# A change to a kernel

A Trainium2 kernel in Tile for eight cores. Each change is traced through the code before it is run; then its result is given, and at the end why.

## The inputs

From the reference program:

~~~python
kernel_name = 'mk_adj_resnorm_d4_adj_r2_5aefa1'
~~~

The reference program's inputs, by name, type and shape, before any split over the cores:

~~~text
x: bfloat16 [64, 128, 256]
adj: bfloat16 [64, 128, 128]
L0_gnn_W1: bfloat16 [512, 256]
L0_gnn_b1: bfloat16 [512]
L0_gnn_gamma: bfloat16 [512]
L0_gnn_beta: bfloat16 [512]
L0_gnn_W2: bfloat16 [256, 512]
L0_gnn_b2: bfloat16 [256]
L1_gnn_W_qk: bfloat16 [128, 256]
L1_gnn_W_v: bfloat16 [256, 256]
L2_gnn_Wv: bfloat16 [256, 256]
L2_gnn_bv: bfloat16 [256]
L2_gnn_aw: bfloat16 [512, 1]
L2_gnn_ab: bfloat16 [1]
L2_gnn_Wk: bfloat16 [3, 256, 256]
L2_gnn_bk: bfloat16 [3, 256]
L3_gnn_w: bfloat16 [256, 256]
L3_gnn_a: bfloat16 [256]
~~~

## The kernel

This version passes the check below. Lines that stand in the diff are not repeated here, as marked.

~~~python
import concourse.bass as bass
import concourse.tile as tile
from concourse import mybir
from concourse.libnrt import (
    PhysicalAddress,
    get_dma_mask_from_physical,
    logical_to_physical_core_id,
)
from concourse.masks import make_identity
from concourse.replica_groups import CoreAddress
BF = mybir.dt.bfloat16
F16 = mybir.dt.float16
F32 = mybir.dt.float32
ALU = mybir.AluOpType
ACT = mybir.ActivationFunctionType
AX = mybir.AxisListType
EIGHT = ("core_a", "core_b", "hbm")
NG = 8
PAIRS = 4
D = 256
EPS = 1e-5
def input_shard_spec():
    return {"x": (EIGHT, None, None), "adj": (EIGHT, None, None)}
def _route_to_rank0(arm):
    node = arm.pa.node_id
    base = arm.logical - arm.logical % 8
    me = arm.pa.phys
    peer = logical_to_physical_core_id(base, node)
    addr = CoreAddress.from_physical(peer)
    return addr.pnc, addr.rid, get_dma_mask_from_physical(me, peer)
def kernel(tc, ins, outs):
    nc = tc.nc
    out = outs[0]
    V, S, G, T = nc.vector, nc.scalar, nc.gpsimd, nc.tensor
    import contextlib
    with contextlib.ExitStack() as st:
        cpool = st.enter_context(tc.sbuf_pool(name="const", bufs=1))
        gpool = st.enter_context(tc.sbuf_pool(name="graphs", bufs=1))
        wk = st.enter_context(tc.sbuf_pool(name="work", bufs=4))
        sm = st.enter_context(tc.sbuf_pool(name="small", bufs=8))
        ps = st.enter_context(tc.psum_pool(name="ps", bufs=8))
        def bank(shape, dt=F32):
            return ps.tile(shape, dt, tag="ps", name="ps")
        adj = gpool.tile([128, NG, 128], BF, name="adj")
        x = gpool.tile([128, NG, D], BF, name="x")
        adj_d = ins["adj"][:, :, :].rearrange("g c e -> c g e")
        x_d = ins["x"][:, :, :].rearrange("g c d -> c g d")
        w1 = cpool.tile([128, 4, 256], BF, name="w1")
# ... lines 49 to 164 stand in the diff
            for i, b in enumerate(blocks):
# ... lines 166 to 210 stand in the diff
            for j, m in enumerate((wv2, w3)):
                transpose_into(vT[:, j, :, :].rearrange("p a b -> p (a b)"),
                               [m[:, k, o * 128:(o + 1) * 128] for o in range(2) for k in range(2)], idb, BF, scopy)
            yield
            for j in range(3):
                pu = bank([128, 2, 128])
                for k in range(2):
# ... lines 218 to 260 stand in the diff
                for i in range(2):
                    T.transpose(p[:, k, i, :], src[:, i, k * 128:(k + 1) * 128], idh[:])
            t = wk.tile([128, 2, 2, 128], F16, name=name)
            scopy(t[:].rearrange("p a b c -> p (a b c)"), p[:].rearrange("p a b c -> p (a b c)"))
            return t
        def layers(pr_):
# ... lines 267 to 319 stand in the diff
            qk = wk.tile([128, 2, 128], F16, name="qk")
            b = bank([128, 512])
            for i in range(2):
                for k in range(2):
                    T.matmul(b[:, i * 128:(i + 1) * 128], lhsT=xT[:, k, i, :], rhs=wqkv[:, k, 0:128],
                             start=k == 0, stop=k == 1)
            scopy(flat(qk[:]), b[:, 0:256])
            yield
# ... lines 328 to 376 stand in the diff
            S.activation(flat(e2[:]), b[:, 0:256], ACT.Exp, bias=cb[:, 1:2], scale=0.2)
            y2 = wk.tile([128, 2, 256], F16, name="y2")
            yp = bank([128, 2, 256])
            for i in range(2):
                for k in range(2):
                    T.matmul(yp[:, i, :], lhsT=xT[:, k, i, :], rhs=wkk[:, 2, k, :], start=k == 0, stop=k == 1)
            yield
            V.tensor_tensor(e1[:], e1[:], e2[:], op=ALU.max)
            al = wk.tile([128, 2, 128], BF, name="al")
            V.tensor_tensor(al[:], e1[:], adjT[:, gs, :], op=ALU.mult)
            scopy(y2[:], yp[:])
            yield
# ... lines 389 to 401 stand in the diff
            y1 = wk.tile([128, 2, 256], F16, name="y1")
            yp = bank([128, 2, 256])
            for i in range(2):
                for k in range(2):
                    T.matmul(yp[:, i, :], lhsT=xT[:, k, i, :], rhs=wkk[:, 1, k, :], start=k == 0, stop=False)
                T.matmul(yp[:, i, :], lhsT=tr[:, i, :], rhs=y2[:, i, :], start=False, stop=True)
            scopy(y1[:], yp[:])
# ... lines 409 to 433 stand in the diff
            e2 = wk.tile([128, 2, 128], BF, name="e2")
            S.activation(e1[:], th[:], ACT.Exp, scale=8.0)
            S.activation(e2[:], th[:], ACT.Exp, scale=0.8)
            xw = wk.tile([128, 2, 256], F16, name="xw")
# ... lines 438 to 444 stand in the diff
            V.tensor_tensor(al[:], e1[:], adjT[:, gs, :], op=ALU.mult)
            scopy(xw[:], yp[:])
            yield
            z = wk.tile([128, 2, 256], F16, name="z")
# ... lines 449 to 468 stand in the diff
            try:
                next(gen)
# ... lines 471 to 498 stand in the diff
~~~

## The check

Each version is built for the chip and then run in the instruction-level simulator with its race detector on. The run must end, and the outputs must be finite and agree with the reference within bounds. A version can fail by a data race, a semaphore race, a deadlock, NaN or inf, wrong values, a read of memory that it has not written, or a refusal by the build. The simulator fills memory that was never written with NaN and refuses most reads of bytes that still belong to an earlier tile. Tile gives a tile its slot at its first write; tiles of one tag take their slots in the order in which the code first writes them, while other ready work may be reordered; a deadlock over slots is found when the kernel is built.

## Change 1, to the kernel above

~~~diff
--- before.py
+++ after.py
@@ -49,116 +49,109 @@
         w2 = cpool.tile([128, 2, 512], BF, name="w2")
         gcol = cpool.tile([128, 4], BF, name="gcol")
         bcol = cpool.tile([128, 4], BF, name="bcol")
+        b1c = cpool.tile([128, 4], BF, name="b1c")
+        b2bc = cpool.tile([128, 256], BF, name="b2bc")
         wqk = cpool.tile([128, 256], BF, name="wqk")
         wv1 = cpool.tile([128, 2, 256], BF, name="wv1")
         wv2 = cpool.tile([128, 2, 256], BF, name="wv2")
         bvc = cpool.tile([128, 2], BF, name="bvc")
         awc = cpool.tile([128, 4], BF, name="awc")
-        ab = cpool.tile([1, 1], BF, name="ab")
+        ab = cpool.tile([128, 1], BF, name="ab")
         wkk = cpool.tile([128, 3, 2, 256], BF, name="wkk")
-        bk = cpool.tile([3, 256], BF, name="bk")
+        bk = cpool.tile([128, 256], BF, name="bk")
         w3 = cpool.tile([128, 2, 256], BF, name="w3")
         a3c = cpool.tile([128, 2], BF, name="a3c")
-        b1 = cpool.tile([1, 512], BF, name="b1")
-        bias2 = cpool.tile([2, 256], F16, name="bias2")
-        b2s = cpool.tile([2, 256], BF, name="b2s")
         def col(name, n):
             ap = ins[name][:] if len(ins[name].shape) == 1 else ins[name][:, :].rearrange("a b -> (a b)")
             return ap.rearrange("(k p) -> p k", p=128)
-        nc.sync.dma_start(out=adj[:, 0:4, :], in_=adj_d[:, 0:4, :])
-        nc.scalar.dma_start(out=adj[:, 4:8, :], in_=adj_d[:, 4:8, :])
-        nc.sync.dma_start(out=x[:, 0:4, :], in_=x_d[:, 0:4, :])
-        nc.scalar.dma_start(out=w1[:], in_=ins["L0_gnn_W1"][:, :].rearrange("(k p) d -> p k d", p=128))
-        nc.sync.dma_start(out=b1[:], in_=ins["L0_gnn_b1"][:].rearrange("(o n) -> o n", o=1))
+        def row(name, n):
+            return ins[name][:].rearrange("(o n) -> o n", o=1).broadcast_to((128, n))
+        for q in range(PAIRS):
+            (nc.sync, nc.scalar)[q % 2].dma_start(out=adj[:, 2 * q:2 * q + 2, :], in_=adj_d[:, 2 * q:2 * q + 2, :])
+            if q == 1:
+                nc.sync.dma_start(out=x[:, 0:2, :], in_=x_d[:, 0:2, :])
+                nc.scalar.dma_start(out=w1[:], in_=ins["L0_gnn_W1"][:, :].rearrange("(k p) d -> p k d", p=128))
         nc.sync.dma_start(out=w2[:], in_=ins["L0_gnn_W2"][:, :].rearrange("(k p) h -> p k h", p=128))
-        nc.sync.dma_start(out=x[:, 4:8, :], in_=x_d[:, 4:8, :])
+        nc.sync.dma_start(out=b1c[:], in_=col("L0_gnn_b1", 512))
         nc.sync.dma_start(out=gcol[:], in_=col("L0_gnn_gamma", 512))
         nc.sync.dma_start(out=bcol[:], in_=col("L0_gnn_beta", 512))
-        nc.sync.dma_start(out=b2s[:], in_=ins["L0_gnn_b2"][:].rearrange("(o n) -> o n", o=1).broadcast_to((2, 256)))
+        nc.sync.dma_start(out=b2bc[:], in_=row("L0_gnn_b2", 256))
+        nc.sync.dma_start(out=x[:, 2:4, :], in_=x_d[:, 2:4, :])
         nc.sync.dma_start(out=wqk[:], in_=ins["L1_gnn_W_qk"][:, :])
         nc.sync.dma_start(out=wv1[:], in_=ins["L1_gnn_W_v"][:, :].rearrange("(k p) d -> p k d", p=128))
+        nc.sync.dma_start(out=x[:, 4:8, :], in_=x_d[:, 4:8, :])
         nc.sync.dma_start(out=wv2[:], in_=ins["L2_gnn_Wv"][:, :].rearrange("(k p) d -> p k d", p=128))
         nc.sync.dma_start(out=awc[:], in_=col("L2_gnn_aw", 512))
         nc.sync.dma_start(out=bvc[:], in_=col("L2_gnn_bv", 256))
-        nc.sync.dma_start(out=ab[:], in_=ins["L2_gnn_ab"][:].rearrange("(o n) -> o n", o=1))
-        nc.sync.dma_start(out=wkk[:], in_=ins["L2_gnn_Wk"][:, :, :].rearrange("l (k p) o -> p l k o", p=128))
-        nc.sync.dma_start(out=bk[:], in_=ins["L2_gnn_bk"][:, :])
+        nc.sync.dma_start(out=ab[:], in_=row("L2_gnn_ab", 1))
         nc.sync.dma_start(out=w3[:], in_=ins["L3_gnn_w"][:, :].rearrange("(k p) o -> p k o", p=128))
         nc.sync.dma_start(out=a3c[:], in_=col("L3_gnn_a", 256))
+        nc.sync.dma_start(out=wkk[:], in_=ins["L2_gnn_Wk"][:, :, :].rearrange("l (k p) o -> p l k o", p=128))
+        V.memset(bk[:], 0.0)
+        nc.sync.dma_start(out=bk[0:3, :], in_=ins["L2_gnn_bk"][:, :])
+        psp = nc.sync.partition_id()
         idb = cpool.tile([128, 128], BF, name="idb")
         idh = cpool.tile([128, 128], F16, name="idh")
         idf = cpool.tile([128, 128], F32, name="idf")
-        id2 = cpool.tile([128, 128], BF, name="id2")
+        id2 = cpool.tile([128, 128], F16, name="id2")
         ones = cpool.tile([128, 128], BF, name="ones")
         onesf = cpool.tile([128, 128], F32, name="onesf")
         mhalf = cpool.tile([128, 8], F32, name="mhalf")
-        rowl = gpool.tile([2, NG * 128], F16, name="rowl")
         make_identity(nc, idf[:])
         V.tensor_copy(idb[:], idf[:])
         V.tensor_copy(idh[:], idf[:])
         V.tensor_scalar(id2[:], idf[:], 2.0, None, op0=ALU.mult)
-        G.memset(ones[:], 1.0)
-        G.memset(onesf[:], 1.0)
-        G.memset(mhalf[:], -0.5)
-        G.memset(rowl[:], 1.0)
+        V.memset(ones[:], 1.0)
+        V.memset(onesf[:], 1.0)
+        V.memset(mhalf[:], -0.5)
         def flat(t):
             return t.rearrange("p a b -> p (a b)")
         def scopy(o, i):
             S.copy(o, i)
+        def spread(c):
+            return c.broadcast_to((128, 128))
         vcopy = V.tensor_copy
         adjT = gpool.tile([128, NG, 128], BF, name="adjT")
         hT = gpool.tile([128, NG, 128], BF, name="hT")
         hN = gpool.tile([128, NG, 128], BF, name="hN")
         pT = gpool.tile([128, NG, 128], BF, name="pT")
-        bd = gpool.tile([128, 2, NG], F32, name="bd")
         ra = gpool.tile([128, NG], F32, name="ra")
         def adjacency(q):
-            gs = slice(4 * q, 4 * q + 4)
-            pa = bank([128, 4, 128], BF)
-            for i in range(4):
-                T.transpose(pa[:, i, :], adj[:, 4 * q + i, :], idb[:])
+            gs = slice(2 * q, 2 * q + 2)
+            pa = bank([128, 2, 128], BF)
+            for i in range(2):
+                T.transpose(pa[:, i, :], adj[:, 2 * q + i, :], idb[:])
             V.tensor_scalar(hN[:, gs, :], adj[:, gs, :], 0.0, None, op0=ALU.not_equal)
             V.tensor_scalar(hT[:, gs, :], pa[:], 0.0, None, op0=ALU.not_equal)
             scopy(adjT[:, gs, :], pa[:])
             yield
-            pd = bank([128, 3, 4])
-            for i in range(4):
-                g = 4 * q + i
-                T.matmul(pd[:, 0, i:i + 1], lhsT=hN[:, g, :], rhs=ones[:, 0:1], start=True, stop=True)
-                T.matmul(pd[:, 1, i:i + 1], lhsT=hT[:, g, :], rhs=adjT[:, g, 0:1], start=True, stop=True)
-                T.matmul(pd[:, 2, i:i + 1], lhsT=adjT[:, g, :], rhs=ones[:, 0:1], start=True, stop=True)
-            gt = sm.tile([128, 2, 4], F32, name="gt")
-            sf = sm.tile([128, 2, 4], F32, name="sf")
-            V.tensor_scalar(sf[:], pd[:, 0:2, :], 1e-37, None, op0=ALU.max)
-            V.tensor_scalar(gt[:], pd[:, 0:2, :], 0.0, None, op0=ALU.is_gt)
+            pd = bank([128, 512])
+            pdv = pd[:, 256:262].rearrange("p (a b) -> p a b", a=3)
+            for i in range(2):
+                g = 2 * q + i
+                T.matmul(pd[:, 256 + i:257 + i], lhsT=hN[:, g, :], rhs=ones[:, 0:1], start=True, stop=True)
+                T.matmul(pd[:, 258 + i:259 + i], lhsT=hT[:, g, :], rhs=adjT[:, g, 0:1], start=True, stop=True)
+                T.matmul(pd[:, 260 + i:261 + i], lhsT=adjT[:, g, :], rhs=ones[:, 0:1], start=True, stop=True)
+            yield
+            gt = sm.tile([128, 2, 2], F32, name="gt")
+            sf = sm.tile([128, 2, 2], F32, name="sf")
+            bd = sm.tile([128, 2, 2], F32, name="bd")
+            V.tensor_scalar(sf[:], pdv[:, 0:2, :], 1e-37, None, op0=ALU.max)
+            V.tensor_scalar(gt[:], pdv[:, 0:2, :], 0.0, None, op0=ALU.is_gt)
             V.reciprocal(sf[:], sf[:])
-            V.tensor_tensor(bd[:, :, gs], sf[:], gt[:], op=ALU.mult)
-            scopy(ra[:, gs], pd[:, 2, :])
-            yield
-            hd = wk.tile([128, 4, 128], BF, name="hd", bufs=2)
-            for i in range(4):
-                g = 4 * q + i
-                V.tensor_scalar(hd[:, i, :], hN[:, g, :], bd[:, 1, g:g + 1], None, op0=ALU.mult)
-            ph = bank([128, 4, 128], BF)
-            for i in range(4):
-                T.transpose(ph[:, i, :], hd[:, i, :], idb[:])
-            yield
-            hb = wk.tile([128, 4, 128], BF, name="hb", bufs=2)
-            for i in range(4):
-                g = 4 * q + i
-                if i % 2:
-                    S.activation(hb[:, i, :], ph[:, i, :], ACT.Copy, scale=bd[:, 0, g:g + 1])
-                else:
-                    V.tensor_scalar(hb[:, i, :], ph[:, i, :], bd[:, 0, g:g + 1], None, op0=ALU.mult)
-            pp = bank([128, 4, 128])
-            for i in range(4):
-                T.matmul(pp[:, i, :], lhsT=hT[:, 4 * q + i, :], rhs=hb[:, i, :], start=True, stop=True)
-            yield
-            scopy(pT[:, gs, :], pp[:])
-            yield
-            pr = bank([1, 512])
-            T.matmul(pr[:], lhsT=ones[:, 0:1], rhs=flat(pT[:, gs, :]), start=True, stop=True)
-            scopy(rowl[0:1, 512 * q:512 * q + 512], pr[:])
+            V.tensor_tensor(bd[:], sf[:], gt[:], op=ALU.mult)
+            scopy(ra[:, gs], pdv[:, 2, :])
+            yield
+            for i in range(2):
+                T.matmul(pd[:, 128 * i:128 * i + 128], lhsT=spread(bd[:, 1, i:i + 1]), rhs=idf[:], start=True, stop=True)
+            hb = wk.tile([128, 2, 128], BF, name="hb", bufs=2)
+            for i in range(2):
+                V.scalar_tensor_tensor(hb[:, i, :], hT[:, 2 * q + i, :], bd[:, 0, i:i + 1], pd[:, 128 * i:128 * i + 128],
+                                       op0=ALU.mult, op1=ALU.mult)
+            yield
+            for i in range(2):
+                T.matmul(pd[:, 256 + 128 * i:384 + 128 * i], lhsT=hT[:, 2 * q + i, :], rhs=hb[:, i, :], start=True, stop=True)
+            scopy(flat(pT[:, gs, :]), pd[:, 256:512])
             yield
         def transpose_into(dst, blocks, ident, dt, copy):
             p = bank([128, len(blocks), 128], dt)
@@ -166,45 +159,61 @@
                 T.transpose(p[:, i, :], b, ident[:])
             copy(dst, flat(p[:]))
         w1T = cpool.tile([128, 2, 512], BF, name="w1T")
-        w2T = cpool.tile([128, 4, 256], F16, name="w2T")
+        w2T = cpool.tile([128, 4, 257], F16, name="w2T")
         w2r = cpool.tile([128, 4, 256], BF, name="w2r")
         w2g = cpool.tile([128, 4, 256], F16, name="w2g")
+        wb = cpool.tile([128, 256], F16, name="wb")
+        b1f = cpool.tile([128, 4], F32, name="b1f")
         wqkv = cpool.tile([128, 2, 384], BF, name="wqkv")
         ub = cpool.tile([128, 3, 2, 128], F16, name="ub")
         cb = cpool.tile([128, 2], F32, name="cb")
+        w3c = cpool.tile([128, 2, 256], F16, name="w3c")
+        xb = gpool.tile([128, NG, D], F16, name="xb")
         def weights1():
+            vcopy(b1f[:], b1c[:])
+            G.tensor_scalar(b2h[:], b2bc[:], 0.5, 0.0, op0=ALU.mult, op1=ALU.add)
             for k in range(2):
                 transpose_into(w1T[:, k, :], [w1[:, h, k * 128:(k + 1) * 128] for h in range(4)], idb, BF,
                                (scopy, vcopy)[k])
             yield
         def weights2():
+            G.tensor_copy(bvb[:], bcol[:].unsqueeze(2).to_broadcast((128, 4, 128)))
             for j in range(2):
                 transpose_into(flat(w2r[:, 2 * j:2 * j + 2, :]),
                                [w2[:, k, h * 128:(h + 1) * 128] for h in (2 * j, 2 * j + 1) for k in range(2)],
-                               idb, BF, vcopy)
+                               idb, BF, scopy)
             gf = cpool.tile([128, 4], F32, name="gf")
             vcopy(gf[:], gcol[:])
             yield
-            pb = bank([1, 256])
-            for h in range(4):
-                T.matmul(pb[:], lhsT=bcol[:, h:h + 1], rhs=w2r[:, h, :], start=h == 0, stop=h == 3)
-            vcopy(bias2[:], b2s[:])
-            vcopy(bias2[0:1, :], pb[:])
-            onh = cpool.tile([128, 128], F16, name="onh")
-            G.memset(onh[:], 1.0 / 512)
-            pm = bank([128, 256])
+            pm = bank([128, 2, 256])
             for h in range(4):
                 V.tensor_scalar(w2g[:, h, :], w2r[:, h, :], gf[:, h:h + 1], None, op0=ALU.mult)
-                T.matmul(pm[:], lhsT=onh[:], rhs=w2g[:, h, :], start=h == 0, stop=h == 3)
-            yield
+                T.matmul(pm[:, 0, :], lhsT=onh[:], rhs=w2g[:, h, :], start=h == 0, stop=h == 3)
             for h in range(4):
-                V.tensor_tensor(w2T[:, h, :], pm[:], w2g[:, h, :], op=ALU.subtract)
-            yield
+                T.matmul(pm[:, 1, :], lhsT=bvb[:, h, :], rhs=w2r[:, h, :], start=h == 0, stop=h == 3)
+            yield
+            for h in range(4):
+                V.tensor_tensor(w2T[:, h, 0:256], w2g[:, h, :], pm[:, 0, :], op=ALU.subtract)
+            scopy(wb[:], pm[:, 1, :])
+            yield
+        onh = cpool.tile([128, 128], F16, name="onh")
+        V.memset(onh[:], 1.0 / 512)
+        V.memset(w2T[:, :, 256:257], 1.0)
+        b2h = cpool.tile([128, 256], BF, name="b2h")
+        bvb = cpool.tile([128, 4, 128], BF, name="bvb")
         def weights3():
-            for k in range(2):
-                transpose_into(wqkv[:, k, :],
-                               [wqk[:, k * 128:(k + 1) * 128]] + [wv1[:, o, k * 128:(k + 1) * 128] for o in range(2)],
-                               idb, BF, scopy)
+            sv = sm.tile([128, 2], F32, name="sv")
+            wvr = cpool.tile([128, 2, 256], F32, name="wvr")
+            for k in range(2):
+                p = bank([128, 3, 128], BF)
+                for j, b in enumerate([wqk[:, k * 128:(k + 1) * 128]] + [wv1[:, o, k * 128:(k + 1) * 128] for o in range(2)]):
+                    T.transpose(p[:, j, :], b, idb[:])
+                scopy(wqkv[:, k, 0:128], p[:, 0, :])
+                S.activation(wvr[:, k, :], flat(p[:, 1:3, :]), ACT.Copy, accum_out=sv[:, k:k + 1])
+            yield
+            V.tensor_scalar(sv[:], sv[:], 1.0 / 256, None, op0=ALU.mult)
+            for k in range(2):
+                V.tensor_scalar(wqkv[:, k, 128:384], wvr[:, k, :], sv[:, k:k + 1], None, op0=ALU.subtract)
             yield
         def weights4():
             vT = cpool.tile([128, 2, 2, 256], BF, name="vT")
@@ -218,43 +227,35 @@
                     for o in range(2):
                         v = (awc[:, o:o + 1], awc[:, 2 + o:3 + o], a3c[:, o:o + 1])[j]
                         T.matmul(pu[:, k, :], lhsT=vT[:, j // 2, o, k * 128:(k + 1) * 128],
-                                 rhs=v.broadcast_to((128, 128)) if False else vbc[j][:, o, :], start=o == 0, stop=o == 1)
+                                 rhs=spread(v), start=o == 0, stop=o == 1)
                 scopy(ub[:, j, :, :], pu[:])
             pc = bank([128, 1])
             n = 0
             for o in range(2):
                 for j in range(2):
-                    T.matmul(pc[:], lhsT=vbc[3][:, o, :], rhs=awc[:, 2 * j + o:2 * j + o + 1], start=n == 0, stop=False)
+                    T.matmul(pc[:], lhsT=spread(bvc[:, o:o + 1]), rhs=awc[:, 2 * j + o:2 * j + o + 1],
+                             start=n == 0, stop=n == 3)
                     n += 1
-            T.matmul(pc[:], lhsT=ones[0:1, :], rhs=ab[:], start=False, stop=True)
-            vcopy(cb[:, 0:1], pc[:])
-            V.tensor_scalar(cb[:, 1:2], pc[:], 0.2, None, op0=ALU.mult)
-            yield
-        vbc = [cpool.tile([128, 2, 128], BF, name="vbc%d" % j) for j in range(4)]
-        def weights4a():
-            for j, (t, o0) in enumerate(((awc, 0), (awc, 2), (a3c, 0), (bvc, 0))):
-                for o in range(2):
-                    G.tensor_copy(vbc[j][:, o, :], t[:, o0 + o:o0 + o + 1].to_broadcast((128, 128)))
+            V.tensor_tensor(cb[:, 0:1], pc[:], ab[:], op=ALU.add)
+            V.tensor_scalar(cb[:, 1:2], cb[:, 0:1], 0.2, None, op0=ALU.mult)
+            yield
+            s3 = sm.tile([128, 2], F32, name="s3")
+            V.reduce_sum(s3[:], w3[:], axis=AX.X)
+            V.tensor_scalar(s3[:], s3[:], 1.0 / 256, None, op0=ALU.mult)
+            for k in range(2):
+                V.tensor_scalar(w3c[:, k, :], w3[:, k, :], s3[:, k:k + 1], None, op0=ALU.subtract)
             yield
         fin = gpool.tile([128, NG, D], BF, name="fin")
-        def pow_rstd(var, name="rstd"):
-            t = sm.tile([128, 2], F32, name="ve")
-            r = sm.tile([128, 2], F32, name=name)
-            G.tensor_scalar(t[:], var, EPS, None, op0=ALU.add)
-            G.tensor_tensor(r[:], t[:], mhalf[:, 0:2], op=ALU.pow)
+        def power(v):
+            r = sm.tile([128, 2], F32, name="rstd")
+            G.tensor_tensor(r[:], v, mhalf[:, 0:2], op=ALU.pow)
             return r
-        def layer_norm(dst, z):
-            bs = sm.tile([128, 2, 6], F32, name="bs")
-            mv = sm.tile([128, 2, 2], F32, name="mv")
-            for i in range(2):
-                V.bn_stats(bs[:, i, :], z[:, i, :])
-            for i in range(2):
-                V.bn_aggr(mv[:, i, :], bs[:, i, :])
-            r = pow_rstd(mv[:, :, 1])
-            yield
-            for i in range(2):
-                V.tensor_scalar(dst[:, i, :], z[:, i, :], mv[:, i, 0:1], r[:, i:i + 1],
-                                op0=ALU.subtract, op1=ALU.mult)
+        def mean_square(z):
+            sq = wk.tile([128, 2, 256], BF, name="sq", bufs=2)
+            ss = sm.tile([128, 2], F32, name="ss")
+            for i in range(2):
+                S.activation(sq[:, i, :], z[:, i, :], ACT.Square, scale=0.0625, accum_out=ss[:, i:i + 1])
+            return ss
         def transposed(src, name):
             p = bank([128, 2, 2, 128], F16)
             for k in range(2):
@@ -267,53 +268,66 @@
             g0 = 2 * pr_
             gs = slice(g0, g0 + 2)
             p = bank([128, 2, 2, 128])
-            for i in range(2):
-                for k in range(2):
-                    T.matmul(p[:, i, k, :], lhsT=x[:, g0 + i, k * 128:(k + 1) * 128], rhs=pT[:, g0 + i, :],
+            for k in range(2):
+                for i in range(2):
+                    T.matmul(p[:, k, i, :], lhsT=x[:, g0 + i, k * 128:(k + 1) * 128], rhs=pT[:, g0 + i, :],
                              start=True, stop=True)
-            pxT = wk.tile([128, 2, 2, 128], BF, name="pxT")
-            scopy(pxT[:], p[:])
-            yield
-            r = wk.tile([128, 2, 512], F16, name="r")
-            s1 = sm.tile([128, 2], F32, name="s1")
-            s2 = sm.tile([128, 2], F32, name="s2")
-            rsq = wk.tile([128, 512], BF, name="rsq", bufs=2)
-            for i in range(2):
-                p = bank([128, 512])
-                T.matmul(p[:], lhsT=ones[0:1, :], rhs=b1[:], start=True, stop=False)
-                for k in range(2):
-                    T.matmul(p[:], lhsT=pxT[:, i, k, :], rhs=w1T[:, k, :], start=False, stop=k == 1)
-                S.activation(r[:, i, :], p[:], ACT.Relu, accum_out=s1[:, i:i + 1])
-                S.activation(rsq[:], r[:, i, :], ACT.Square, accum_out=s2[:, i:i + 1])
+            pxT = wk.tile([128, 2, 256], BF, name="pxT")
+            scopy(flat(pxT[:]), p[:].rearrange("p a b c -> p (a b c)"))
+            for i in range(2):
+                G.tensor_tensor(xb[:, g0 + i, :], x[:, g0 + i, :], b2h[:], op=ALU.add)
+            yield
+            rT = wk.tile([128, 4, 256], F16, name="rT", bufs=2)
+            rq = wk.tile([128, 4, 256], BF, name="rq", bufs=2)
+            for hh in range(2):
+                p = bank([128, 2, 256])
+                for j in range(2):
+                    h = 2 * hh + j
+                    for k in range(2):
+                        T.matmul(p[:, j, :], lhsT=w1T[:, k, h * 128:(h + 1) * 128], rhs=pxT[:, k, :],
+                                 start=k == 0, stop=k == 1)
+                S.activation(rT[:, 2 * hh, :], p[:, 0, :], ACT.Relu, bias=b1f[:, 2 * hh:2 * hh + 1])
+                V.tensor_scalar(rT[:, 2 * hh + 1, :], p[:, 1, :], b1f[:, 2 * hh + 1:2 * hh + 2], 0.0, op0=ALU.add, op1=ALU.max)
+                V.tensor_tensor(rq[:, 2 * hh:2 * hh + 2, :], rT[:, 2 * hh:2 * hh + 2, :], rT[:, 2 * hh:2 * hh + 2, :], op=ALU.mult)
+                yield
+            rw = [bank([128, 512]) for i in range(2)]
+            st_ = sm.tile([128, 2, 2], F32, name="st")
+            for i in range(2):
+                for h in range(4):
+                    T.matmul(rw[i][:, 0:257], lhsT=rT[:, h, i * 128:(i + 1) * 128], rhs=w2T[:, h, :], start=h == 0, stop=h == 3)
+                for h in range(4):
+                    T.matmul(rw[i][:, 257:258], lhsT=rq[:, h, i * 128:(i + 1) * 128], rhs=ones[:, 0:1], start=h == 0, stop=h == 3)
+                V.tensor_scalar(st_[:, :, i], rw[i][:, 256:258], 1.0 / 512, None, op0=ALU.mult)
             yield
             vr = sm.tile([128, 2], F32, name="vr")
-            V.scalar_tensor_tensor(vr[:], s1[:], -1.0 / (512 * 512), s1[:], op0=ALU.mult, op1=ALU.mult)
-            V.scalar_tensor_tensor(vr[:], s2[:], 1.0 / 512, vr[:], op0=ALU.mult, op1=ALU.add)
-            rs = pow_rstd(vr[:])
-            yield
-            p2 = wk.tile([128, 2, 128], BF, name="p2")
-            for i in range(2):
-                V.tensor_scalar(p2[:, i, :], pT[:, g0 + i, :], rs[:, i:i + 1], None, op0=ALU.mult)
-            phTs = []
-            for i in range(2):
-                p = bank([128, 4, 128])
-                for h in range(4):
-                    T.matmul(p[:, h, :], lhsT=r[:, i, h * 128:(h + 1) * 128], rhs=p2[:, i, :], start=True, stop=True)
-                phT = wk.tile([128, 4, 128], F16, name="phT", bufs=8)
-                S.mul(phT[:], p[:], -1.0)
-                phTs.append(phT)
-            yield
+            V.scalar_tensor_tensor(vr[:], st_[:, 0, :], -1.0, st_[:, 0, :], op0=ALU.mult, op1=ALU.mult)
+            V.scalar_tensor_tensor(vr[:], st_[:, 1, :], EPS, vr[:], op0=ALU.add, op1=ALU.add)
+            rs = power(vr[:])
+            yield
+            t = wk.tile([128, 2, 256], F16, name="t")
+            for i in range(2):
+                V.scalar_tensor_tensor(t[:, i, :], rw[i][:, 0:256], rs[:, i:i + 1], wb[:], op0=ALU.mult, op1=ALU.add)
+            yield
+            zp = bank([128, 2, 256])
+            for i in range(2):
+                T.matmul(zp[:, i, :], lhsT=id2[:], rhs=xb[:, g0 + i, :], start=True, stop=False)
+                T.matmul(zp[:, i, :], lhsT=pT[:, g0 + i, :], rhs=t[:, i, :], start=False, stop=True)
             z = wk.tile([128, 2, 256], F16, name="z")
-            zp = bank([128, 2, 256])
-            for i in range(2):
-                T.matmul(zp[:, i, :], lhsT=id2[:], rhs=x[:, g0 + i, :], start=True, stop=False)
-                T.matmul(zp[:, i, :], lhsT=rowl[:, (g0 + i) * 128:(g0 + i + 1) * 128], rhs=bias2[:], start=False, stop=False)
-                for h in range(4):
-                    T.matmul(zp[:, i, :], lhsT=phTs[i][:, h, :], rhs=w2T[:, h, :], start=False, stop=h == 3)
             scopy(z[:], zp[:])
             yield
+            bs = sm.tile([128, 2, 6], F32, name="bs")
+            mv = sm.tile([128, 2, 2], F32, name="mv")
+            for i in range(2):
+                V.bn_stats(bs[:, i, :], z[:, i, :])
+            for i in range(2):
+                V.bn_aggr(mv[:, i, :], bs[:, i, :])
+            vr = sm.tile([128, 2], F32, name="vr")
+            V.tensor_scalar(vr[:], mv[:, :, 1], EPS, None, op0=ALU.add)
+            r = power(vr[:])
+            yield
             x1 = wk.tile([128, 2, 256], F16, name="x1")
-            yield from layer_norm(x1, z)
+            for i in range(2):
+                V.tensor_scalar(x1[:, i, :], z[:, i, :], mv[:, i, 0:1], r[:, i:i + 1], op0=ALU.subtract, op1=ALU.mult)
             yield
             xT = transposed(x1, "x1T")
             yield
@@ -328,49 +342,52 @@
             for i in range(2):
                 T.matmul(b[:, 256 + 64 * i:320 + 64 * i], lhsT=adjT[:, g0 + i, :], rhs=qk[:, i, 64:128],
                          start=True, stop=True)
-            qa = wk.tile([128, 2, 64], F32, name="qa")
+            qa = wk.tile([128, 2, 64], F32, name="qa", bufs=2)
             ww = sm.tile([128, 2], F32, name="ww")
-            V.tensor_tensor(qa[:], b[:, 256:384].rearrange("p (a b) -> p a b", a=2), qk[:, :, 0:64], op=ALU.mult)
-            V.reduce_sum(ww[:], qa[:], axis=AX.X)
-            yield
-            T.transpose(b[0:2, 384:512], ww[:], idf[:])
-            mx = sm.tile([2, 1], F32, name="mx")
-            V.reduce_max(mx[:], b[0:2, 384:512], axis=AX.X)
-            dg = sm.tile([2, 2], F32, name="dg")
-            V.tensor_scalar(dg[:], idf[0:2, 0:2], mx[:], None, op0=ALU.mult)
-            yield
-            T.matmul(b[:, 0:2], lhsT=onesf[0:2, :], rhs=dg[:], start=True, stop=True)
+            for i in range(2):
+                V.scalar_tensor_tensor(qa[:, i, :], b[:, 256 + 64 * i:320 + 64 * i], 1.0, qk[:, i, 0:64],
+                                       op0=ALU.mult, op1=ALU.mult, accum_out=ww[:, i:i + 1])
+            yield
+            for i in range(2):
+                T.matmul(b[:, 128 * i:128 * i + 128], lhsT=spread(ww[:, i:i + 1]), rhs=idf[:], start=True, stop=True)
+            vp = bank([128, 2, 256])
+            for i in range(2):
+                for k in range(2):
+                    T.matmul(vp[:, i, :], lhsT=xT[:, k, i, :], rhs=wqkv[:, k, 128:384], start=k == 0, stop=k == 1)
+            mx = sm.tile([128, 2], F32, name="mx")
+            V.reduce_max(mx[:], b[:, 0:256].rearrange("p (a b) -> p a b", a=2), axis=AX.X)
             wm = sm.tile([128, 2], F32, name="wm")
-            V.tensor_tensor(wm[:], ww[:], b[:, 0:2], op=ALU.subtract)
+            V.tensor_tensor(wm[:], ww[:], mx[:], op=ALU.subtract)
             ee = sm.tile([128, 2], F32, name="ee")
             S.activation(ee[:], wm[:], ACT.Exp, scale=0.125)
             yield
-            T.matmul(b[:, 4:6], lhsT=onesf[:], rhs=ee[:], start=True, stop=True)
+            T.matmul(b[:, 384:386], lhsT=onesf[:], rhs=ee[:], start=True, stop=True)
             rr = sm.tile([128, 2], F32, name="rr")
-            V.reciprocal(rr[:], b[:, 4:6])
+            V.reciprocal(rr[:], b[:, 384:386])
             V.tensor_tensor(rr[:], ee[:], rr[:], op=ALU.mult)
-            vp = bank([128, 2, 256])
-            for i in range(2):
-                for k in range(2):
-                    T.matmul(vp[:, i, :], lhsT=xT[:, k, i, :], rhs=wqkv[:, k, 128:384], start=k == 0, stop=k == 1)
             yield
             z = wk.tile([128, 2, 256], F16, name="z")
             for i in range(2):
                 V.scalar_tensor_tensor(z[:, i, :], vp[:, i, :], rr[:, i:i + 1], x1[:, i, :],
                                        op0=ALU.mult, op1=ALU.add)
+            ss = mean_square(z)
+            yield
+            vr = sm.tile([128, 2], F32, name="vr")
+            V.tensor_scalar(vr[:], ss[:], EPS, None, op0=ALU.add)
+            r = power(vr[:])
             yield
             x2 = wk.tile([128, 2, 256], F16, name="x2")
-            yield from layer_norm(x2, z)
+            for i in range(2):
+                V.tensor_scalar(x2[:, i, :], z[:, i, :], r[:, i:i + 1], None, op0=ALU.mult)
             yield
             xT = transposed(x2, "x2T")
             yield
             b = bank([128, 512])
-            for i in range(2):
-                o = slice(128 * i, 128 * i + 128)
-                for k in range(2):
-                    T.matmul(b[:, o], lhsT=xT[:, k, i, :], rhs=ub[:, 0, k, :], start=k == 0, stop=False)
-                for k in range(2):
-                    T.matmul(b[:, o], lhsT=ub[:, 1, k, :], rhs=xT[:, k, i, :], start=False, stop=k == 1)
+            for k in range(2):
+                T.matmul(b[:, 0:256], lhsT=ub[:, 1, k, :], rhs=flat(xT[:, k, :, :]), start=k == 0, stop=False)
+            for i in range(2):
+                for k in range(2):
+                    T.matmul(b[:, 128 * i:128 * i + 128], lhsT=xT[:, k, i, :], rhs=ub[:, 0, k, :], start=False, stop=i + k == 2)
             e1 = wk.tile([128, 2, 128], BF, name="e1")
             e2 = wk.tile([128, 2, 128], BF, name="e2")
             S.activation(flat(e1[:]), b[:, 0:256], ACT.Exp, bias=cb[:, 0:1])
@@ -389,13 +406,13 @@
             for i in range(2):
                 T.matmul(b[:, i:1 + i], lhsT=al[:, i, :], rhs=ones[:, 0:1], start=True, stop=True)
             ri = sm.tile([128, 2], F32, name="ri")
+            rib = sm.tile([128, 2], BF, name="rib")
             V.tensor_scalar(ri[:], b[:, 0:2], 1e-12, None, op0=ALU.add)
-            V.reciprocal(ri[:], ri[:])
-            dr = wk.tile([128, 2, 128], BF, name="dr")
-            for i in range(2):
-                V.tensor_scalar(dr[:, i, :], idb[:], ri[:, i:i + 1], None, op0=ALU.mult)
-            yield
-            T.matmul(b[:, 256:512], lhsT=ones[:], rhs=flat(dr[:]), start=True, stop=True)
+            with nc.allow_low_precision(reason="row scale of a bf16 matrix"):
+                V.reciprocal(rib[:], ri[:])
+            yield
+            for i in range(2):
+                T.matmul(b[:, 256 + 128 * i:384 + 128 * i], lhsT=spread(rib[:, i:i + 1]), rhs=idb[:], start=True, stop=True)
             tr = wk.tile([128, 2, 128], BF, name="tr")
             V.tensor_tensor(tr[:], b[:, 256:512].rearrange("p (a b) -> p a b", a=2), al[:], op=ALU.mult)
             yield
@@ -409,25 +426,36 @@
             yield
             yp = bank([128, 2, 256])
             for i in range(2):
-                T.matmul(yp[:, i, :], lhsT=ones[0:3, :], rhs=bk[:], start=True, stop=False)
+                T.matmul(yp[:, i, :], lhsT=ones[:], rhs=bk[:], start=True, stop=False)
                 for k in range(2):
                     T.matmul(yp[:, i, :], lhsT=xT[:, k, i, :], rhs=wkk[:, 0, k, :], start=False, stop=False)
                 T.matmul(yp[:, i, :], lhsT=tr[:, i, :], rhs=y1[:, i, :], start=False, stop=True)
             z = wk.tile([128, 2, 256], F16, name="z")
-            V.scalar_tensor_tensor(z[:], yp[:], 0.0, x2[:], op0=ALU.max, op1=ALU.add)
+            zs = sm.tile([128, 2], F32, name="zs")
+            for i in range(2):
+                V.scalar_tensor_tensor(z[:, i, :], yp[:, i, :], 0.0, x2[:, i, :], op0=ALU.max, op1=ALU.add,
+                                       accum_out=zs[:, i:i + 1])
+            ss = mean_square(z)
+            yield
+            vr = sm.tile([128, 2], F32, name="vr")
+            zm = sm.tile([128, 2], F32, name="zm")
+            V.tensor_scalar(zm[:], zs[:], 1.0 / 256, None, op0=ALU.mult)
+            V.scalar_tensor_tensor(vr[:], zm[:], -1.0, zm[:], op0=ALU.mult, op1=ALU.mult)
+            V.scalar_tensor_tensor(vr[:], vr[:], EPS, ss[:], op0=ALU.add, op1=ALU.add)
+            r = power(vr[:])
             yield
             x3 = wk.tile([128, 2, 256], F16, name="x3")
-            yield from layer_norm(x3, z)
+            for i in range(2):
+                V.tensor_scalar(x3[:, i, :], z[:, i, :], zm[:, i:i + 1], r[:, i:i + 1], op0=ALU.subtract, op1=ALU.mult)
             yield
             xT = transposed(x3, "x3T")
             yield
             b = bank([128, 512])
-            for i in range(2):
-                o = slice(128 * i, 128 * i + 128)
-                for k in range(2):
-                    T.matmul(b[:, o], lhsT=xT[:, k, i, :], rhs=ub[:, 2, k, :], start=k == 0, stop=False)
-                for k in range(2):
-                    T.matmul(b[:, o], lhsT=ub[:, 2, k, :], rhs=xT[:, k, i, :], start=False, stop=k == 1)
+            for k in range(2):
+                T.matmul(b[:, 0:256], lhsT=ub[:, 2, k, :], rhs=flat(xT[:, k, :, :]), start=k == 0, stop=False)
+            for i in range(2):
+                for k in range(2):
+                    T.matmul(b[:, 128 * i:128 * i + 128], lhsT=xT[:, k, i, :], rhs=ub[:, 2, k, :], start=False, stop=i + k == 2)
             th = wk.tile([128, 2, 128], F32, name="th")
             S.activation(flat(th[:]), b[:, 0:256], ACT.Tanh, scale=0.125)
             e1 = wk.tile([128, 2, 128], BF, name="e1")
@@ -438,7 +466,7 @@
             yp = bank([128, 2, 256])
             for i in range(2):
                 for k in range(2):
-                    T.matmul(yp[:, i, :], lhsT=xT[:, k, i, :], rhs=w3[:, k, :], start=k == 0, stop=k == 1)
+                    T.matmul(yp[:, i, :], lhsT=xT[:, k, i, :], rhs=w3c[:, k, :], start=k == 0, stop=k == 1)
             yield
             V.tensor_tensor(e1[:], e1[:], e2[:], op=ALU.max)
             al = wk.tile([128, 2, 128], BF, name="al")
@@ -449,20 +477,59 @@
             up = bank([128, 2, 256])
             for i in range(2):
                 T.matmul(b[:, i:i + 1], lhsT=al[:, i, :], rhs=ones[:, 0:1], start=True, stop=True)
+            for i in range(2):
                 T.matmul(up[:, i, :], lhsT=al[:, i, :], rhs=xw[:, i, :], start=True, stop=True)
             rt = sm.tile([128, 2], F32, name="rt")
             V.reciprocal(rt[:], b[:, 0:2])
             V.tensor_tensor(rt[:], rt[:], ra[:, gs], op=ALU.mult)
+            yield
             for i in range(2):
                 V.scalar_tensor_tensor(z[:, i, :], up[:, i, :], rt[:, i:i + 1], x3[:, i, :], op0=ALU.mult, op1=ALU.add)
-            yield
-            yield from layer_norm(fin[:, gs, :], z)
-            yield
-        SKEW = 5
-        plan = [(0.0, 0, adjacency(0)), (2.5, 1, weights1()), (4.5, 2, adjacency(1)), (5.5, 3, weights2()),
-                (9.0, 4, weights3()), (8.5, 5, weights4a()), (14.0, 6, weights4())]
+            ss = mean_square(z)
+            yield
+            vr = sm.tile([128, 2], F32, name="vr")
+            V.tensor_scalar(vr[:], ss[:], EPS, None, op0=ALU.add)
+            r = power(vr[:])
+            yield
+            for i in range(2):
+                V.tensor_scalar(fin[:, g0 + i, :], z[:, i, :], r[:, i:i + 1], None, op0=ALU.mult)
+            yield
+            send(pr_)
+            yield
+            yield
+            yield
+            store(pr_)
+        gat = gpool.tile([128, 8, NG, D], BF, name="gat")
+        out_v = out[:, :, :].rearrange("(r g) c d -> c r g d", r=8)
+        cc = st.enter_context(tc.collective(replica_groups=[list(range(8))], sems=PAIRS, shared_outs=[gat[:]]))
+        started = []
+        def send(p):
+            gs = slice(2 * p, 2 * p + 2)
+            for arm in tc.SwitchCoreId([mybir.EngineType.Pool], n=128):
+                if arm.logical % 8 == 0:
+                    if not started:
+                        cc.wait_entry_barrier(synchronizes=[])
+                    inc = 0
+                    for rk in range(1, 8):
+                        peer = logical_to_physical_core_id(arm.logical + rk, arm.pa.node_id)
+                        inc += bin(get_dma_mask_from_physical(peer, arm.pa.phys)).count("1")
+                    cc.wait_inc(cc.sems[p], inc, acquire=[gat[:, :, gs, :]])
+                else:
+                    pnc, rid, mask = _route_to_rank0(arm)
+                    cc.remote_dma(gat[:, arm.logical % 8, gs, :], fin[:, gs, :], remote_sem=cc.sems[p],
+                                  pid=pnc, routing_id=rid, dma_engine_mask=mask)
+            started.append(p)
+        def store(p):
+            gs = slice(2 * p, 2 * p + 2)
+            with tc.If(psp == 0):
+                nc.sync.dma_start(out=out_v[:, 0, gs, :], in_=fin[:, gs, :])
+                for g in range(2 * p, 2 * p + 2):
+                    nc.sync.dma_start(out=out_v[:, 1:8, g, :], in_=gat[:, 1:8, g, :])
+        SKEW = 6
+        plan = [(0.0, 0, weights1()), (0.5, 1, weights2()), (5.0, 3, weights3()), (9.0, 6, weights4())]
         for pr_ in range(PAIRS):
-            plan.append((6.5 + SKEW * pr_, 10 + pr_, layers(pr_)))
+            plan.append((-5.0 + 2.0 * pr_, 10 + pr_, adjacency(pr_)))
+            plan.append((1.0 + SKEW * pr_, 20 + pr_, layers(pr_)))
         while plan:
             t, n, gen = min(plan, key=lambda e: e[:2])
             plan.remove((t, n, gen))
@@ -471,28 +538,3 @@
                 plan.append((t + 1, n, gen))
             except StopIteration:
                 pass
-        gat = gpool.tile([128, 8, NG, D], BF, name="gat")
-        out_v = out[:, :, :].rearrange("(r g) c d -> c r g d", r=8)
-        with tc.collective(replica_groups=[list(range(8))], sems=PAIRS, shared_outs=[gat[:]]) as cc:
-            for pr_ in range(PAIRS):
-                gs = slice(2 * pr_, 2 * pr_ + 2)
-                for arm in tc.SwitchCoreId([mybir.EngineType.Pool], n=128):
-                    if arm.logical % 8 == 0:
-                        if pr_ == 0:
-                            cc.wait_entry_barrier(synchronizes=[])
-                        inc = 0
-                        for rk in range(1, 8):
-                            peer = logical_to_physical_core_id(arm.logical + rk, arm.pa.node_id)
-                            inc += bin(get_dma_mask_from_physical(peer, arm.pa.phys)).count("1")
-                        cc.wait_inc(cc.sems[pr_], inc, acquire=[gat[:, :, gs, :]])
-                    else:
-                        pnc, rid, mask = _route_to_rank0(arm)
-                        cc.remote_dma(gat[:, arm.logical % 8, gs, :], fin[:, gs, :], remote_sem=cc.sems[pr_],
-                                      pid=pnc, routing_id=rid, dma_engine_mask=mask)
-        pid = nc.partition_id()
-        with tc.If(pid == 0):
-            for pr_ in range(PAIRS):
-                gs = slice(2 * pr_, 2 * pr_ + 2)
-                nc.sync.dma_start(out=out_v[:, 0, gs, :], in_=fin[:, gs, :])
-                for g in range(2 * pr_, 2 * pr_ + 2):
-                    nc.scalar.dma_start(out=out_v[:, 1:8, g, :], in_=gat[:, 1:8, g, :])
~~~

### Trace

1. Hunk by hunk.
- Constants and loads: `b1c`, `b2bc`, `[128,1]` `ab`, `[128,256]` `bk` (memset, then DMA into rows 0:3); `b1`, `bias2`, `b2s` and `rowl` go; DMAs are reordered; `psp = nc.sync.partition_id()`.
- `adjacency`: pairs instead of fours, one `pd` bank, `spread` matmuls in place of transposes.
- Weights: `w2T` with 257 columns, `wb`, `xb`, `b2h`, `bvb`, centred `wqkv` and `w3c`; `vbc` goes.
- Norms: `power`, `mean_square`, sums by `accum_out`.
- `layers`: hidden dimension on partitions (`rT`, `rq`), `rw` banks, new softmax and score groups.
- Tail: `tc.collective` entered before the loop; `send` and `store` per pair; new plan times.

2. Names and order. Are `b2h`, `onh`, `bvb`, `gat` and `cc` bound before use? The generators run only in the `while plan` loop, after every definition. By time: adjacency(0) runs at -5..-1 and writes `pT` for graphs 0,1 at -1; layers(0) first reads it at 1. weights1 writes `w1T`, `b1f`, `b2h` at 0. weights2 runs at 0.5, 1.5, 2.5 and writes `w2T` and `wb` at 2.5; layers(0) reads `w2T` at 4 and `wb` at 6. weights3 finishes `wqkv` at 6, read at 11. weights4 at 9, 10, 11 writes `ub`, `cb`, `w3c`; the first `ub` read is at 19. For pair 3, adjacency runs 1..5 and layers starts at 19. Every write precedes its read.

3. `adjacency`. `pdv` views columns 256..261: columns 256+i, 258+i, 260+i are a=0,1,2, matching the old `pd[:, 0..2, i]`. The row matmul gives sum_p bd[p,1,i]*I[p,j] = bd[j,1,i] in every partition, both operands F32. `hb` is then hT * bd0 (partition) * bd1 (column), equal to the old scaled transpose. Does a second `start=True` in this bank lose anything? It clears bits, not data, by the Trainium skill's PSUM page, and each group is finished before the next opens. The write to 256:512 follows the reads of `pdv`, an overlap that Tile tracks.

4. `spread` operands. A step of 0 along the free dimension leaves dim 0 a normal partition step. Dtypes pair as F32/F32 (`bd`, `ww` with `idf`) and BF/BF (`rib`, `awc`, `bvc`), or BF `vT` with BF `awc` or `a3c`. Legal.

5. First layer algebra. `pxT[:, k, :]` holds columns (i, c); `p[:, j, :]` is hidden block h by 256, and `b1f[:, h]` is hidden h*128+p, matching `col`. `rw[i][:, 0:257]` gives the centred product and, from the memset column 256, the sum of r; column 257 gets the sum of `rq`. The second group's start clears bits only, so 0:257 survives. `st_[:, 0, i]` is the mean and `st_[:, 1, i]` the mean square; vr = ms + eps - mean². The old code had `pm - w2g` with `S.mul(..., -1.0)`; both signs are now positive, so the product agrees. Old `rowl` row 0 times the beta row equals pT^T applied to `wb`; 2*(x + b2/2) gives 2x + b2. Agreed.

6. Do ScalarE and VectorE collide on `p`, one reading `p[:, 0, :]` and the other `p[:, 1, :]`? They share a bank, and the PSUM page says reads against reads collide. Both belong to one tile, and Tile serializes same-bank accesses of two engines within a tensor. Closed.

7. Norms without a mean. Layer 1: `x1` has zero row mean and `wqkv[:, k, 128:384]` is centred over its 256 outputs, so z has zero mean apart from rounding. Square with scale 0.0625 sums z²/256. Layer 3 uses `w3c` likewise. Layer 2 is not centred, and there `zs` and `zm` supply the mean. `accum_out` must sum for `op1=ALU.mult` in `ww` and `op1=ALU.add` in `zs`; the Trainium skill does not say how this op folds. That stays open, a residual risk. The accumulators are F32, and the BF reciprocal has its `allow_low_precision`.

8. Score groups. `b[:, 0:256]` is started at k=0 and accumulated at k=1; then both 128-column parts add with `start=False`. Every column's bit is set, so all add. Only i=k=1 carries `stop`; does the first half stay open? On the chip `last_mm` has no observable effect by the PSUM page, and the readers come after all six matmuls, the last of which carries `stop`; how the simulator takes the first half is left open here. Values agree with the old sum.

9. Softmax. `spread(ww)` makes each row of `b[:, 128i..]` hold all of `ww`; `reduce_max` gives the maximum on every partition. It overwrites columns 0:256 after `qk` was copied. Columns 384:386 are written by a start matmul before the reciprocal reads them.

10. Other operands. `bk` rows 3..127 are zero by the memset, which the DMA into rows 0:3 follows as a tracked overlap, so `ones[:]` over 128 rows adds the same three rows. `V.scalar_tensor_tensor` takes at most one tensor from PSUM: `pd`, `rw[i]`, `vp`, `yp` or `up`. GpSimd touches only SBUF, `b2bc`, `bcol`, `x`, `b2h`, `vr` and `mhalf` among it.

11. Slots. Eight `ps` banks. Held over yields: `pd` over four segments, at most two at once since adjacency starts are 2 apart; `rw` two, segments 4 to 6; `b` 11 to 14; `vp` 13 to 15; later one or two. With a skew of 6, local segments 5, 11, 17, 23 coincide: two `rw`, one `b`, none, and one or two more. The early `pd` banks coincide only with pair 0. Below eight. `rT` with two buffers lives segments 2 to 4, shorter than the skew. Small tags have eight. The SBUF use falls by several KiB per partition, with `r`, `phT` and others removed, so no sum is needed.

12. Tail. `send(p)` runs after `fin` for the pair is written. On rank 0 Pool stops in `wait_inc` until seven peers have sent pair p; do peers need rank 0's later work? Their sends depend on their own `fin`, not on rank 0's later work, so no cycle forms. `started` is appended after the whole switch, so the entry barrier is emitted once, for p=0, as with `pr_ == 0` earlier. Each pair has its own `cc.sems[p]`, with `inc` computed as before. `store` reads `gat[:, 1:8, g, :]` for g in 2p, 2p+1, all within the acquired slice.

13. `tc.If(psp == 0)` holds only `nc.sync` DMAs, matching the engine that read the id, and all sync loads were issued before it, so a blocked If starves no load. The stack exits `cc` before the pools, because it was entered last.

14. Weighing. No fault is found. The riskiest new access is the per-pair read of `gat` while later pairs still arrive; `cc.wait_inc(cc.sems[p], inc, acquire=[gat[:, :, gs, :]])` closes it. The residue is the folding of `accum_out` and the builder's view of the single-engine If. The forecast is a pass.

Verdict before the run: it passes the check (chance of passing: 77 in 100).

### Result

The version passed the check.

## Why change 1 passed

A near version read memory that it had not written, or went out of bounds:

~~~text
concourse.bass_interp.WorkerFailure: Worker process crashed during simulation: 1 (exit code 1), 2 (exit code 1), 3 (exit code 1), 4 (exit code 1), 5 (exit code 1), 6 (exit code 1), 7 (exit code 1), 8 (exit code 1)
Worker 1 raised RuntimeError: Attempt to read data for sbuf tensor b2h_189 (id: 48) accessed memory that's uninitialized
(The other workers' errors are in this exception's `raised`, and on stderr.)
~~~

From that version to this one:

~~~diff
--- before.py
+++ after.py
@@ -172,4 +172,5 @@
         def weights1():
             vcopy(b1f[:], b1c[:])
+            G.tensor_scalar(b2h[:], b2bc[:], 0.5, 0.0, op0=ALU.mult, op1=ALU.add)
             for k in range(2):
                 transpose_into(w1T[:, k, :], [w1[:, h, k * 128:(k + 1) * 128] for h in range(4)], idb, BF,
@@ -177,5 +178,4 @@
             yield
         def weights2():
-            G.tensor_scalar(b2h[:], b2bc[:], 0.5, 0.0, op0=ALU.mult, op1=ALU.add)
             G.tensor_copy(bvb[:], bcol[:].unsqueeze(2).to_broadcast((128, 4, 128)))
             for j in range(2):
@@ -388,5 +388,5 @@
             for i in range(2):
                 for k in range(2):
-                    T.matmul(b[:, 128 * i:128 * i + 128], lhsT=xT[:, k, i, :], rhs=ub[:, 0, k, :], start=False, stop=k == 1)
+                    T.matmul(b[:, 128 * i:128 * i + 128], lhsT=xT[:, k, i, :], rhs=ub[:, 0, k, :], start=False, stop=i + k == 2)
             e1 = wk.tile([128, 2, 128], BF, name="e1")
             e2 = wk.tile([128, 2, 128], BF, name="e2")
@@ -456,5 +456,5 @@
             for i in range(2):
                 for k in range(2):
-                    T.matmul(b[:, 128 * i:128 * i + 128], lhsT=xT[:, k, i, :], rhs=ub[:, 2, k, :], start=False, stop=k == 1)
+                    T.matmul(b[:, 128 * i:128 * i + 128], lhsT=xT[:, k, i, :], rhs=ub[:, 2, k, :], start=False, stop=i + k == 2)
             th = wk.tile([128, 2, 128], F32, name="th")
             S.activation(flat(th[:]), b[:, 0:256], ACT.Tanh, scale=0.125)
@@ -527,5 +527,5 @@
                     nc.sync.dma_start(out=out_v[:, 1:8, g, :], in_=gat[:, 1:8, g, :])
         SKEW = 6
-        plan = [(0.0, 0, weights1()), (2.5, 1, weights2()), (5.0, 3, weights3()), (9.0, 6, weights4())]
+        plan = [(0.0, 0, weights1()), (0.5, 1, weights2()), (5.0, 3, weights3()), (9.0, 6, weights4())]
         for pr_ in range(PAIRS):
             plan.append((-5.0 + 2.0 * pr_, 10 + pr_, adjacency(pr_)))
~~~

The version is free of that read of unwritten memory because each weight is written, in traced order, before `layers(0)` first reads it. The rule comes from the code (`while plan` advances the generator with the smallest time) and from the message on reading unwritten memory.

The near version wrote `b2h` in the first segment of `weights2()`, planned at 2.5. `layers(0)` starts at 1.0, and its first segment computes `xb` with `b2h[:]`. That read was traced 1.5 before the write, and Worker 1's message reports the resulting read of unwritten `b2h_189`. Here `G.tensor_scalar(b2h[:], b2bc[:], 0.5, ...)` stands in `weights1()` at 0.0.

The plan edit was needed as well. From 2.5, the third segment of `weights2()`, which fills `w2T[:, h, 0:256]`, runs at 4.5; the `rw` matmuls of `layers(0)` read it at 4.0. Moving `b2h` alone would leave that read early (not run). `(0.5, 1, weights2())` brings the fill to 2.5 and also puts `wb` there, before its read at 6.0. The plan edit alone would order `b2h` too, at 0.5 against 1.0 (not run).

The two `stop=` hunks do not bear on the message, which names `b2h`.

On a chip. No chip run of this version is shown, and a pass in the simulator leaves that open.

The trace in hindsight. The forecast was right. Step 2 decided it: `b2h` at 0, `w2T` and `wb` at 2.5, against reads at 1, 4 and 6; these recount correctly, as do `wqkv` 6 against 11 and the `ub` read at 19.

Step 12 is false in "On rank 0 Pool stops in `wait_inc`": by default that call only declares the count and holds no engine. Rank 0's later accesses of the acquired `gat` slice wait, so the `store` reads carry the wait. Its conclusion of no cycle stands.

The pass settles, for the simulator, step 7's doubt about `accum_out` folding and step 14's about the single-engine If. Step 11's bank count leaves out the weight generators' banks. Step 10's list of PSUM inputs leaves out `b`, which feeds the `qa` op; the other tensor there, `qk`, is in SBUF, so its limit of one still holds.

To carry over. When setup work is interleaved with consumers by planned start times, compute the time of the exact generator segment that writes each tile and compare it with the segment that first reads it, for every tile that the generator fills.
